# A change to a kernel

A Trainium2 kernel in raw Bass for eight cores. Each change is traced through the code before it is run; then its result is given, and at the end why.

## The inputs

From the reference program:

~~~python
kernel_name = 'mk_seq_postln_d2_jaxref_r8_812db2'
~~~

The reference program's inputs, by name, type and shape, before any split over the cores:

~~~text
L0_attn_x: float32 [4, 512, 512]
L0_attn_wq: float32 [512, 4096]
L0_attn_wk: float32 [512, 1024]
L0_attn_wv: float32 [512, 1024]
L0_attn_wo: float32 [4096, 512]
L0_ffn_w12: float32 [1024, 512]
L0_ffn_b12: float32 [1024]
L0_ffn_w3: float32 [512, 512]
L0_ffn_b3: float32 [512]
L1_attn_w_attn: float32 [512, 1536]
L1_attn_b_attn: float32 [1536]
L1_attn_w_proj: float32 [512, 512]
L1_attn_b_proj: float32 [512]
L1_ffn_w12: float32 [1024, 512]
L1_ffn_b12: float32 [1024]
L1_ffn_w3: float32 [512, 512]
L1_ffn_b3: float32 [512]
~~~

## The kernel

This version passes the check below. Parts that the changes do not touch are left out, as marked.

~~~python
import numpy as np
import concourse.bass as bass
from concourse import mybir
from contextlib import ExitStack
P = 128
CORES = 8
BATCH, SEQ, HID = 4, 512, 512
SHARE = CORES // BATCH
TT = SEQ // P
HC = HID // P
GROUPS, QH, HD = 8, 4, 128
L0_SCALE = float(HD) ** -0.5
H1, D1 = 32, 16
CH = HID // P
HPC = P // D1
PAIRS = HPC // 2
PR = 2 * D1
PV = 64
GR = 4
# ... lines 20 to 37 left out
def build(nc, x, xT, weights, b12, b12_rows, battn, bias_rows, rope, mask0, rel, ident, headscale, out):
# ... lines 39 to 41 left out
    with ctx:
# ... lines 43 to 49 left out
        xn = sb("xn", [P, TT, HID])
# ... lines 51 to 54 left out
        v_hl = sb("v_hl", [P, 2, 2, TT, P], f32r)
        v1 = sb("v1", [P, TT, HID + PV - D1])
        pT_hl = sb("pT_hl", [P, 2, 2, 7 * P], f32r)
        aT_h = sb("aT_h", [P, 4, SEQ], f32r)
        aT_l = sb("aT_l", [P, 4, SEQ], f32r)
# ... lines 60 to 79 left out
        pT_h, pT_l = pT_hl[:, 0], pT_hl[:, 1]
# ... lines 81 to 93 left out
        k1 = ((aT_h[:, 0:2, OWN:SEQ], aT_l[:, 0:2, OWN:SEQ]),
              tuple(pT_all[:, a:a + SEQ].rearrange("p (a k) -> p a k", a=2) for a in (2048, 2048 + SEQ)))
        q1_h, q1_l = aT_h[:, 2:4, OWN:SEQ], aT_l[:, 2:4, OWN:SEQ]
        k_stack = tuple(b[:, :, :, :].rearrange("p l b k -> p (l b) k") for b in (k_hl, q_hl))
        q_stack = (v_hl[:, :, :, :, :].rearrange("p b l (e t) d -> p (b l) e (t d)", e=2),
                   pT_all[:, 0:2048].rearrange("p (r e q) -> p r e q", r=PAIRS, e=2))
        bank = [ctx.enter_context(nc.psum_tensor(f"bank{i}", [P, 512], f32)) for i in range(8)]
        A, S, T, O = bank[0:2], bank[2:4], bank[4:6], bank[6:8]
# ... lines 102 to 124 left out
        s_a_free = [sem(f"proj_bank_free{i}") for i in range(2)]
# ... lines 126 to 129 left out
        s_o = [sem(f"out_bank_full{i}") for i in range(2)]
        s_o_free = [sem(f"out_bank_free{i}") for i in range(2)]
# ... lines 132 to 144 left out
        s_pT = sem("pT_ready")
        s_aT_h = sem("aT_high_done")
        s_aT = sem("aT_ready")
# ... lines 148 to 194 left out
        HALF_TILES = ((0, 1), (2, 3))
        OWN_TILES = (0, 2)
        LN_TILES = (*HALF_TILES, *HALF_TILES, (0,), (2,), OWN_TILES)
        LN_DONE = (0, 2, 4, 6, 8, 9, 10)
        TRANSPOSES = ((0, (0, 1), 0), (1, (2, 3), 256), (2, (0, 1), 0), (3, (2, 3), 256))
        FFNS = ((1, 0, (0, 1)), (2, 256, (2, 3)))
# ... lines 201 to 203 left out
        XT_BANK, UP_BANK, GT_BANK, DOWN_BANK = ((PJ, O[0]), T), bank[1:3], ((PJ, bank[0]), T), O
        def after(eng, s, count):
            if count > 0:
                eng.wait_ge(s, count)
# ... lines 208 to 212 left out
        def split_parts(name, i):
            key, off = slot_of(name)
            half = LOADS[LOAD_NO[name]][2] // 2
            return key, slice(off + i * half, off + (i + 1) * half), stage[:, i, 0:half]
# ... lines 217 to 224 left out
        LAST_UNIT = UNITS - CU
# ... lines 226 to 228 left out
        def heads_of(u):
            if u >= LAST_UNIT + PAIRS:
                return [(LAST_HEAD + u - LAST_UNIT - PAIRS, 1, slice(0, YK))]
            if u >= LAST_UNIT:
                return [(LAST_HEAD + 2 * (u - LAST_UNIT) + e, 0, slice(e * XK, (e + 1) * XK)) for e in range(2)]
            H, j = 2 * (u // 3), u % 3
            if j == 1:
                return [(H + e, 0, slice(e * XK, (e + 1) * XK)) for e in range(2)]
            return [(H + j // 2, 1, slice(0, YK))]
        block = ctx.enter_context(nc.Block())
        @block.sync
        def _(sp):
            def load_half(name, i):
                m = LOAD_NO[name]
                cols = LOADS[m][2] // 2
                after(sp, s_split[i], m)
# ... lines 245 to 248 left out
            def load_bias(k, used):
                after(sp, s_biased, used)
                sp.dma_start(bias_t[:, :], bias_rows[k]).then_inc(s_bias, 16)
            def stack(c):
                def move(dst, src, r):
                    for i, part in enumerate(src):
                        to, rows = slice(PR * i, PR * (i + 1)), slice(PR * r, PR * (r + 1))
                        sp.dma_start(word(dst[to, r]), word(part[rows, :, :])).then_inc(s1_stack[c % 2][r], 16)
                k_h1, k_l1 = k1[c % 2]
                sp.wait_ge(s1_k, c + 1)
                after(sp, s1_s, CU * (c - 1))
                keys = k_stack[c % 2].rearrange("p r (a k) -> p r a k", a=2)
                ahead = 1 if c < 2 else PAIRS
                for r in range(ahead):
                    move(keys, (k_h1, k_l1, k_h1), r)
                sp.wait_ge(s1_q, 2 * c + 2)
                for r in range(PAIRS):
                    move(q_stack[c % 2], (q1_h, q1_h, q1_l), r)
                    if r + ahead < PAIRS:
                        move(keys, (k_h1, k_l1, k_h1), r + ahead)
# ... lines 269 to 277 left out
            for dst, src in ((cos_t, rope[0]), (sin_t, rope[1]), (mask_t, mask0)):
                sp.dma_start(dst, src).then_inc(s_rope, 16)
# ... lines 280 to 283 left out
            for dst, src in ((headscale_t[:, :, :], headscale), (battn_t[:, :], battn), (b12_t[:, :], b12)):
                sp.dma_start(dst, src).then_inc(s_const, 16)
# ... lines 286 to 309 left out
        def _(pool):
            highs = [0]
            def split(name):
                m = LOAD_NO[name]
                for i in range(2):
                    key, part, src = split_parts(name, i)
                    pool.wait_ge(s_stage[i], 16 * m + 16)
                    pool.sem_inc(s_seen["pool"], 1)
                    for a in range(part.start, part.stop, 256):
                        piece, raw = slice(a, a + 256), src[:, a - part.start:a - part.start + 256]
# ... lines 320 to 322 left out
                        last = nc.gpsimd.tensor_tensor(w_l[key][:, piece], raw, word(w_h[key][:, piece]), ALU.subtract)
# ... lines 324 to 334 left out
            for name, _, _ in LOADS[EARLY:LOAD_NO["query1"]]:
                if name[0] in "kqo" and name[-1] in "234567" and len(name) <= 3:
# ... lines 337 to 341 left out
                    else:
                        pool.wait_ge(s_o[1], 4 * g + 4)
                elif name in ("up0a", "up0b"):
                    pool.wait_ge(s_a[1], 3 * (LAST - (name == "up0a")) + 3)
                elif name == "down0":
                    pool.wait_ge(s_o[1], 4 * (LAST - 1) + 4)
                elif name == "key1":
                    pool.wait_ge(s_a[0], 3 * LAST + 2)
                elif name == "value1":
                    add_bias(0, 2, (0, 1))
                    pool.wait_ge(s_wo_last, TT)
# ... lines 353 to 362 left out
            pool.wait_ge(s1_vproj, TT)
# ... lines 364 to 370 left out
        def three(out_ap, ah, al, bh, bl, first=True, last=True, skip=False):
            nc.tensor.matmul(out_ap, ah, bh, start=first, stop=False, skip_group_check=skip)
            nc.tensor.matmul(out_ap, ah, bl, start=False, stop=False, skip_group_check=skip)
            return nc.tensor.matmul(out_ap, al, bh, start=False, stop=last, skip_group_check=skip)
        def project(out_ap, name, width, col, moving, each=None, chunks=range(HC)):
            key, off = slot_of(name)
            for c in chunks:
# ... lines 378 to 380 left out
                last = three(out_ap, w_h[key][:, a:a + P], w_l[key][:, a:a + P],
# ... lines 382 to 387 left out
        def down(out_ap, name, lo, chunks=range(4)):
            key, _ = slot_of(name)
            for c in chunks:
                last = three(out_ap, aT_h[:, c, lo:lo + P], aT_l[:, c, lo:lo + P],
                             w_h[key][:, c * 512:(c + 1) * 512], w_l[key][:, c * 512:(c + 1) * 512],
                             c == 0, c == 3)
            return last
        Q_BANK = ((1, 0), (1, 1), (0, 2), (1, 2))
        def k_bank(n):
            return O[1] if n == 1 else A[0]
        T_BLOCKS = [[(0, 0), (1, 0), (1, 1), (2, 1)], [(2, 2), (3, 2), (3, 3)]]
        @block.tensor
        def _(pe):
# ... lines 401 to 403 left out
            def transpose_x(ev):
                ln, tiles, _ = TRANSPOSES[ev]
                after(pe, s_xT, 2 * ev)
                for i, t in enumerate(tiles):
                    pe.wait_ge(s_ln, LN_DONE[ln] + i + 1)
                    for c in range(HC):
                        at = (c % 2) * 256 + i * P
                        last = nc.tensor.transpose(T[c // 2][:, at:at + P], xn[:, t, c * P:(c + 1) * P], ident_t[:, :])
# ... lines 412 to 417 left out
                return each
            def project_early(out_ap, name, width, moving, ev):
                w, _ = slot_of(name)
                for c in range(HC):
                    if c % 2 == 0:
                        pe.wait_ge(s_tr_h, 2 * ev + c // 2 + 1)
                    a = slice(c * width, c * width + P)
                    nc.tensor.matmul(out_ap, w_h[w][:, a], moving(xT_h, c), start=c == 0, stop=False)
                    nc.tensor.matmul(out_ap, w_l[w][:, a], moving(xT_h, c), start=False, stop=False)
                for c in range(HC):
                    xT_chunk(ev)(c)
                    nc.tensor.matmul(out_ap, w_h[w][:, c * width:c * width + P], moving(xT_l, c), start=False,
                                     stop=c == HC - 1)
            def l0_step(n):
                front, back = n < GROUPS, n > 0
                n1, p, pb = n - 1, n % 2, (n - 1) % 2
                def x_chunk(c):
                    pe.wait_ge(s_x0, c + 1)
                    pe.wait_ge(s_split[c // 2], 1)
                def q_chunk(c):
                    pe.wait_ge(s_split[c // 2], 2)
                def k(n):
                    if n > 0:
                        weights_ready(f"kv{n}")
                    if n != 1:
                        after(pe, s_a_free[0], 3 * n)
                    project(k_bank(n)[:, :], f"kv{n}", 256, 0, all_tokens, x_chunk if n == 0 else None).then_inc(s_a[0], 1)
                def v(n):
                    after(pe, s_a_free[0], 3 * n + (n != 1))
                    project(A[0][:, :], f"kv{n}", 256, P, all_tokens).then_inc(s_a[0], 1)
                def q(n, h):
                    if h == 0 and n > 0:
                        weights_ready(f"q{n}")
                    b, use = Q_BANK[h]
                    after(pe, s_a_free[b], 3 * n + use)
                    project(A[b][:, :], f"q{n}", 512, h * P, all_tokens, q_chunk if n == h == 0 else None) \
                        .then_inc(s_a[b], 1)
                def scores(h):
                    pe.wait_ge(s_q, 4 * n + h + 1)
                    if h == 0:
                        pe.wait_ge(s_k, n + 1)
                    for i in range(TT):
                        if i % 2 == 0:
                            after(pe, s_s_free[i // 2], 4 * n + h)
                        lo = P if i == 0 else 0
                        k0 = (i - 1) * P + lo
                        last = three(S[i // 2][:, (i % 2) * 256 + lo:(i % 2) * 256 + 256],
                                     q_h[:, h % 2, i * P:(i + 1) * P], q_l[:, h % 2, i * P:(i + 1) * P],
                                     k_h[:, p, k0:(i + 1) * P], k_l[:, p, k0:(i + 1) * P])
                        if i % 2 == 1:
                            last.then_inc(s_s[i // 2], 1)
                def transposes(n, h):
                    if n == 0 and h == 0:
                        pe.wait_ge(s_ident, 16)
                    pe.wait_ge(s_p, 4 * n + h + 1)
                    for b in range(2):
                        after(pe, s_t_free[b], (5 * n + h + (h > 0)) if b == 0 else (4 * n + h))
                        for k, (i, j) in enumerate(T_BLOCKS[b]):
                            c0 = (j - i + 1) * P
                            last = nc.tensor.transpose(T[b][:, k * P:(k + 1) * P],
                                                       probs[:, h % 2, i, c0:c0 + P], ident_t[:, :])
                        last.then_inc(s_t[b], 1)
                def v_transposes():
                    pe.wait_ge(s_vT, n + 1)
                    after(pe, s_t_free[0], 5 * n + 1)
                    for t in range(TT):
# ... lines 484 to 517 stand in the diff
                def wo_chunk(c):
                    if c == 0:
                        weights_ready(f"o{n1}")
                        for b in range(2):
                            pe.wait_ge(s_a_free[b], 3 * GROUPS)
                            pe.wait_ge(s_s_free[b], 4 * GROUPS)
                    for t in HALF_TILES[0]:
# ... lines 525 to 557 stand in the diff
                    scores(1)
                    if not back:
                        q(n, 3)
                    transposes(n, 0)
                    if not back:
                        k(1)
                if back and front:
                    wo_tile(1)
                if front:
                    if back:
                        q(n, 3)
                    v_transposes()
                    scores(2)
                    if not back:
                        q(1, 0)
                if back and front:
                    wo_tile(2)
                if front:
                    transposes(n, 1)
                if back and n < LAST:
                    wo_tile(3)
                if front:
                    scores(3)
# ... lines 581 to 587 stand in the diff
            def ffn_up(f, ms):
                needed, lo, _ = FFNS[f]
                def tokens(part, c):
                    return part[:, c, lo:lo + 256]
                for m in ms:
                    name = f"up0{'ab'[m // 2]}"
                    if f == 0 and m % 2 == 0:
                        weights_ready(name)
                    after(pe, s_g, 4 * (f - 1) + m + 1)
                    if m == 0:
                        project_early(bank[m][:, 0:256], name, 512, tokens, needed - 1)
                    else:
                        project(bank[m][:, 0:256], name, 512, (m % 2) * P, tokens)
                    project(bank[m][:, 256:512], name, 512, 256 + (m % 2) * P, tokens).then_inc(s_up, 1)
            def ffn_down(f, chunks):
                _, lo, _ = FFNS[f]
                if f == chunks[0] == 0:
                    weights_ready("down0")
                after(pe, s_added, f)
                for c in chunks:
                    pe.wait_ge(s_gT, 4 * f + c + 1)
                    for i in range(2):
                        last = down(O[i][:, :], "down0", lo + i * P, (c,))
                        if c == 3:
                            last.then_inc(s_down, 1)
            def l1_values(t):
                if t == 0:
                    weights_ready("value1")
                for c in range(HC):
                    if t == 0:
                        xT_chunk(2)(c)
                    last = three(bank[V_BANK[t]][:, :], xT_h[:, c, t * P:(t + 1) * P], xT_l[:, c, t * P:(t + 1) * P],
                                 w_h["o1"][:, c * 512:(c + 1) * 512], w_l["o1"][:, c * 512:(c + 1) * 512],
                                 c == 0, c == HC - 1)
                last.then_inc(s1_vproj, 1)
            def l1_first_keys(c, half):
                if c == 0 and half == 0:
                    weights_ready("key1")
                tokens = slice(half * 256, half * 256 + 256)
                last = project(K_BANK[c][:, tokens], "key1", 512, c * P, lambda part, k: part[:, k, tokens],
                               xT_chunk(3) if half else None)
                if half:
                    last.then_inc(s1_kproj, 1)
            def l1_keys(c, chunks):
                if chunks[0] == 0:
                    pe.wait_ge(s1_qraw, c)
                    after(pe, s1_aT, c - 2)
                last = project(K_BANK[c][:, :], "key1", 512, c * P, all_tokens, chunks=chunks)
                if chunks[-1] == HC - 1:
                    last.then_inc(s1_kproj, 1)
            def l1_queries(c, chunks):
                if chunks[0] == 0:
                    if c == 0:
                        weights_ready("query1")
                        pe.wait_ge(s1_v, 2)
                    elif c > 1:
                        pe.wait_ge(s1_k, c + 1)
                last = project(Q_BANK1[c][:, 0:OWN].rearrange("p (y a s) -> p y a s", y=2, a=2), "query1", 512, c * P,
                               own_tokens, chunks=chunks)
                if chunks[-1] == HC - 1:
                    last.then_inc(s1_qproj, 1)
            def l1_scores(u):
                c = u // CU
                r = heads_of(u)[0][0] % HPC // 2
                if u % 3 == 0 or LAST_UNIT <= u < LAST_UNIT + PAIRS:
                    pe.wait_ge(s1_stack[c % 2][r], 96 * (c // 2 + 1))
                if u == 0:
                    pe.wait_ge(s1_v, 1)
                after(pe, s1_masked, u - 2)
# ... lines 657 to 661 left out
            def l1_transposes(u):
                pe.wait_ge(s1_exp, u + 1)
                after(pe, s1_pT[u % 2], u // 2)
# ... lines 665 to 670 left out
            def l1_pv(u):
                pe.wait_ge(s1_pT[u % 2], u // 2 + 1)
                if u == 0:
                    pe.wait_ge(s1_v, TT)
                g = u // GU if u < LAST_UNIT else GROUPS1 - 2 + (u >= LAST_UNIT + PAIRS)
                if g == 0 or u == group_end(g - 1):
                    after(pe, s1_nat, g - 1)
                for H, which, cols in heads_of(u):
                    to = (which * GR + H % GR if u < LAST_UNIT else H % HPC) * PV
                    keys = 4 if which else 2
                    for j in range(keys):
                        at = cols.start + j * P
                        last = nc.tensor.matmul(O[g % 2][:, to:to + PV], pT1[:, u % 3, at:at + P],
                                                v1[:, j, H * D1:H * D1 + PV], start=j == 0, stop=j == keys - 1)
# ... lines 685 to 700 left out
            def l1_proj(i, chunks):
                for c in chunks:
# ... lines 703 to 710 left out
                    last = down(PROJ_BANK[i][:, :], "proj1", i * P, (c,))
# ... lines 712 to 725 left out
            def own_up(i, half, parts=(0, 1)):
# ... lines 727 to 731 left out
                after(pe, s2_add, (half + 1) * i)
                out_ap, tokens = UP_BANK[half][:, :], slice(i * P, (i + 1) * P)
                for c, part in [(c, part) for part in parts for c in range(HC)]:
                    weights = slice(c * 512, (c + 1) * 512)
# ... lines 736 to 752 left out
            def own_down(i, chunks):
# ... lines 754 to 756 left out
                for c in chunks:
                    if c % 2 == 0:
                        pe.wait_ge(s2_gT, 2 * i + c // 2 + 1)
                    last = down(DOWN_BANK[i][:, :], "down1", i * P, (c,))
# ... lines 761 to 805 left out
                        l1_proj(0, range(CH))
                if k >= 8 and c + 2 < CH:
                    l1_keys(c + 2, range(k - 8, k - 7))
            l1_pv(UNITS - 2)
            l1_pv(UNITS - 1)
            l1_proj(1, (0,))
            l1_last_out_transposes(1)
            own_transposes(0)
            l1_proj(1, range(1, CH))
            own_up(0, 0)
            own_up(0, 1, (0,))
            own_transposes(1)
            own_up(0, 1, (1,))
            own_up(1, 0)
            own_gated_transposes(0, 0)
            own_gated_transposes(0, 1)
            own_up(1, 1)
            own_down(0, range(2))
            own_gated_transposes(1, 0)
            own_down(0, range(2, HC))
            own_gated_transposes(1, 1)
            own_down(1, range(HC))
        @block.scalar
        def _(act):
            def copy(dst, src):
                return nc.scalar.activation(dst, src, ACT.Copy)
            def transpose_x(ev):
                lo = TRANSPOSES[ev][2]
                for b in range(2):
                    act.wait_ge(s_tr, 2 * ev + b + 1)
                    copy(xT_h[:, 2 * b:2 * b + 2, lo:lo + 256], T[b][:, :].rearrange("p (c s) -> p c s", c=2)) \
                        .then_inc(s_tr_h, 1)
            def l0_step(n):
                front, back = n < GROUPS, n > 0
                n1, p = n - 1, n % 2
                def swap(n, item):
                    b, use = (0, 0) if item == 0 else Q_BANK[item - 1]
                    sbuf = item % 2
                    sidx = (3 * n + item // 2) if sbuf == 0 else (2 * n + item // 2)
                    src = k_bank(n) if item == 0 else A[b]
                    act.wait_ge(s_a[b], 3 * n + use + 1)
                    after(act, s_swap_free[sbuf], sidx)
                    copy(work[0:64, sbuf, :], src[64:128, :])
                    copy(work[64:128, sbuf, :], src[0:64, :]).then_inc(s_swap[sbuf], 1)
                def high(n, item):
                    dst = k_h[:, n % 2, :] if item == 0 else q_h[:, (item - 1) % 2, :]
                    act.wait_ge(s_rot, 5 * n + item + 1)
                    copy(dst, work[:, 2 + item % 2, :]).then_inc(s_rot_h, 1)
                def v_copy():
                    act.wait_ge(s_a[0], 3 * n + 2)
                    copy(work[:, 4, :], A[0][:, :]).then_inc(s_vT, 1)
                    act.wait_ge(s_vT, n + 1)
                    act.sem_inc(s_a_free[0], 1)
                def exps(h):
                    for i in range(TT):
                        lo = P if i == 0 else 0
                        act.wait_ge(s_masked, 16 * n + 4 * h + i + 1)
                        col = (h % 2) * 4 + i
                        nc.scalar.activation(probs[:, h % 2, i, lo:256], probs[:, h % 2, i, lo:256], ACT.Exp,
                                             bias=negmax[:, col:col + 1], scale=-1.0,
                                             accum_out=sums[:, col:col + 1]).then_inc(s_exp, 1)
                def pT_high(n, h):
                    for b in range(2):
                        act.wait_ge(s_t[b], (5 * n + 1 + h + (h > 0)) if b == 0 else (4 * n + h + 1))
                        w = len(T_BLOCKS[b]) * P
                        copy(pT_h[:, h % 2, b * 512:b * 512 + w], T[b][:, 0:w]).then_inc(s_pT_h, 1)
# ... lines 872 to 898 stand in the diff
                    swap(n, 3)
                    high(n, 3)
                    pT_high(n, 0)
                    exps(1)
                    swap(n, 4)
                    v_high()
                    high(n, 4)
                    exps(2)
                    if n == 0:
                        swap(1, 0)
                    pT_high(n, 1)
                    exps(3)
                    if n == 0:
                        high(1, 0)
                    aT_high(n, 0)
                    pT_high(n, 2)
            def ffn_tanh(f, m):
                act.wait_ge(s_up, 4 * f + m + 1)
                after(act, s_g, 4 * f + m - 1)
                nc.scalar.activation(work[:, m % 2, 0:256], bank[m][:, 0:256], ACT.Tanh, scale=0.5,
                                     bias=hb12_t[:, m:m + 1]).then_inc(s_tanh, 1)
            def gated_high(f, m):
                lo = FFNS[f][1]
                act.wait_ge(s_g, 4 * f + m + 1)
                copy(aT_h[:, m, lo:lo + 256], work[:, 2 + m % 2, 0:256]).then_inc(s_g_h, 1)
            def gather_own(i):
                act.wait_ge(s_tr, 2 * (2 + i) + 2)
                t = OWN_TILES[i]
                copy(xn[64:P, t, :], xn[64:P, t + 1, :]).then_inc(s1_own, 1)
            def l1_k_high(c):
                for r in range(PAIRS):
                    after(act, s1_stack[c % 2][r], 96 * (c // 2))
                act.wait_ge(s1_kproj, c + 1)
                nc.scalar.activation(k1[c % 2][0], K_BANK[c][:, :].rearrange("p (a k) -> p a k", a=2), ACT.Identity,
                                     bias=battn_t[:, CH + c:CH + c + 1]).then_inc(s1_kh, 1)
            def l1_q_raw(c):
                act.wait_ge(s1_qproj, c + 1)
                after(act, s1_q, 2 * c)
                nc.scalar.activation(q_raw, Q_BANK1[c][:, 0:OWN], ACT.Identity,
                                     bias=battn_t[:, c:c + 1]).then_inc(s1_qraw, 1)
            def l1_q_high(c):
                for r in range(PAIRS):
                    after(act, s1_stack[(c - 1) % 2][r], 96 * ((c + 1) // 2))
                act.wait_ge(s1_qraw, c + 1)
                for e in range(2):
                    nc.scalar.activation(q1_h[:, e, :], q_raw, ACT.Copy, scale=headscale_t[:, c, e:e + 1]) \
                        .then_inc(s1_qh, 1)
            def l1_exp(u):
                act.wait_ge(s1_masked, u + 1)
                for H, which, cols in heads_of(u):
                    nm = (u % RING) * 2 + H % 2
                    pr = probs1[:, u % RING, cols]
                    last = nc.scalar.activation(pr, pr, ACT.Exp, bias=negmax[:, nm:nm + 1], scale=-1.0,
                                                accum_out=sums1[:, which, H:H + 1])
                last.then_inc(s1_exp, 1)
            def l1_pT(u):
                act.wait_ge(s1_t, u + 1)
                after(act, s1_pv, u - 2)
                copy(pT1[:, u % 3, :], T[0][:, :]).then_inc(s1_pT[0], 1)
            def l1_aT_high(c):
                act.wait_ge(s1_natT, c + 1)
                copy(aT_h[:, c, 0:OWN], PJ[:, OWN:2 * OWN]).then_inc(s1_aT_h, 1)
            def l1_last_aT_high(i):
                act.wait_ge(s1_natT, CH + i)
                copy(aT_h[:, CH - 1, i * P:(i + 1) * P], LAST_OUT_BANK[i][:, 0:P]).then_inc(s1_aT_h, 1)
            def own_xT_high(i):
                for b in range(2):
                    act.wait_ge(s2_tr, 2 * i + b + 1)
                    copy(xT_h[:, 2 * b:2 * b + 2, i * P:(i + 1) * P],
# ... lines 968 to 972 left out
            def own_gated_high(i, half):
                act.wait_ge(s2_gtr, 2 * i + half + 1)
                copy(aT_h[:, 2 * half:2 * half + 2, i * P:(i + 1) * P],
                     GT_BANK[i][half][:, 0:256].rearrange("p (c s) -> p c s", c=2)).then_inc(s2_g_h, 1)
            def first_weights_high(name, i):
                key, part, src = split_parts(name, i)
                act.wait_ge(s_stage[i], 16 * LOAD_NO[name] + 16)
                copy(w_h[key][:, part], src).then_inc(s_high0, 1)
            def x_high(c):
                act.wait_ge(s_xraw[c], 16)
                copy(xT_h[:, c, :], x_raw[:, c, :]).then_inc(s_x0_h, 1)
# ... lines 984 to 1045 left out
        def _(dve):
# ... lines 1047 to 1049 left out
                ins.then_inc(c_dve, 1)
                dve.wait_ge(c_dve, count[0])
            def low(dst, src, high):
                return nc.vector.tensor_tensor(dst, src, word(high), ALU.subtract)
            def transpose_x(ev):
                lo = TRANSPOSES[ev][2]
                for b in range(2):
                    dve.wait_ge(s_tr_h, 2 * ev + b + 1)
                    low(xT_l[:, 2 * b:2 * b + 2, lo:lo + 256], T[b][:, :].rearrange("p (c s) -> p c s", c=2),
                        xT_h[:, 2 * b:2 * b + 2, lo:lo + 256]).then_inc(s_xT, 1)
            def l0_step(n):
                front, back = n < GROUPS, n > 0
                n1, p = n - 1, n % 2
                def rotate(n, item):
                    b = 0 if item == 0 else Q_BANK[item - 1][0]
                    sbuf = item % 2
                    sidx = (3 * n + item // 2) if sbuf == 0 else (2 * n + item // 2)
                    rot = work[:, 2 + item % 2, :]
                    dve.wait_ge(s_swap[sbuf], sidx + 1)
                    src = k_bank(n) if item == 0 else A[b]
                    nc.vector.tensor_tensor(rot, src[:, :], cos_t, ALU.mult).then_inc(s_a_free[b], 1)
                    link(nc.vector.tensor_tensor(work[:, sbuf, :], work[:, sbuf, :], sin_t, ALU.mult))
                    nc.vector.tensor_tensor(rot, rot, work[:, sbuf, :], ALU.add).then_inc(s_rot, 1)
                    dve.wait_ge(s_rot, 5 * n + item + 1)
                    dve.sem_inc(s_swap_free[sbuf], 1)
                def rot_low(n, item):
                    dve.wait_ge(s_rot_h, 5 * n + item + 1)
                    rot = work[:, 2 + item % 2, :]
                    if item == 0:
                        low(k_l[:, n % 2, :], rot, k_h[:, n % 2, :]).then_inc(s_k, 1)
                    else:
                        q = (item - 1) % 2
                        low(q_l[:, q, :], rot, q_h[:, q, :]).then_inc(s_q, 1)
                def mask(h):
                    for i in range(TT):
                        lo = P if i == 0 else 0
                        col = (h % 2) * 4 + i
                        if i % 2 == 0:
                            dve.wait_ge(s_s[i // 2], 4 * n + h + 1)
                            dve.sem_inc(s_seen["dve"], 1)
                        nc.vector.tensor_tensor_reduce(
                            out=probs[:, h % 2, i, lo:256], in0=S[i // 2][:, (i % 2) * 256 + lo:(i % 2) * 256 + 256],
                            in1=mask_t[:, i % 2, lo:256], scale=-L0_SCALE, scalar=BIG, op0=ALU.add, op1=ALU.min,
                            accum_out=negmax[:, col:col + 1]).then_inc(s_masked, 1)
                        if i % 2 == 1:
                            dve.wait_ge(s_masked, 16 * n + 4 * h + i + 1)
                            dve.sem_inc(s_s_free[i // 2], 1)
                def normalise(h):
                    c0 = (h % 2) * 4
                    dve.wait_ge(s_exp, 16 * n + 4 * h + 4)
                    link(nc.vector.reciprocal(recips[:, c0:c0 + 4], sums[:, c0:c0 + 4]))
                    for i in range(TT):
                        lo = P if i == 0 else 0
                        pr = probs[:, h % 2, i, lo:256]
                        last = nc.vector.tensor_scalar(pr, pr, recips[:, c0 + i:c0 + i + 1], None, ALU.mult)
                    last.then_inc(s_p, 1)
                def pT_low(n, h):
                    for b in range(2):
                        w = len(T_BLOCKS[b]) * P
                        seg = slice(b * 512, b * 512 + w)
                        dve.wait_ge(s_pT_h, 8 * n + 2 * h + b + 1)
                        low(pT_l[:, h % 2, seg], T[b][:, 0:w], pT_h[:, h % 2, seg]).then_inc(s_t_free[b], 1)
                    dve.wait_ge(s_t_free[1], 4 * n + h + 1)
                    dve.sem_inc(s_pT, 1)
                def v_low():
                    dve.wait_ge(s_v_h, n + 1)
                    low(v_hl[:, p, 1, :, :], T[0][:, :].rearrange("p (t d) -> p t d", d=P),
# ... lines 1117 to 1127 stand in the diff
                    if n1 == LAST:
                        dve.wait_ge(s_wo_last, t + 1)
                        nc.vector.tensor_tensor(xn[:, t, :], bank[t][:, :], xn[:, t, :], ALU.add).then_inc(s_whole, 1)
                        return
                    dve.wait_ge(s_o[t % 2], 4 * n1 + 3 + t // 2)
                    nc.vector.tensor_tensor(xn[:, t, :], O[t % 2][:, :], xn[:, t, :], ALU.add) \
                        .then_inc(s_o_free[t % 2], 1)
# ... lines 1135 to 1154 stand in the diff
                    normalise(0)
                    rotate(n, 3)
                    mask(1)
                    rot_low(n, 3)
                    pT_low(n, 0)
                if back:
                    accumulate(0)
                if front:
                    normalise(1)
                if back:
                    accumulate(1)
                if front:
                    rotate(n, 4)
                    v_low()
                    rot_low(n, 4)
                    mask(2)
                    normalise(2)
                else:
                    dve.wait_ge(s_whole, 2)
                    layernorm(0)
                if back:
                    accumulate(2)
                if front:
                    pT_low(n, 1)
                if back and n != LAST:
                    accumulate(3)
                if front:
                    mask(3)
                if n == LAST:
                    accumulate(3)
                if n == 0:
                    rotate(1, 0)
                if front:
                    normalise(3)
                    if n == 0:
                        rot_low(1, 0)
                    aT_low(n, 0)
                    pT_low(n, 2)
            def ln_tile_stats(k, t):
                link(nc.vector.bn_stats(stats[:, k, :], xn[:, t, :]))
                link(nc.vector.bn_aggr(meanvar[:, k, :], stats[:, k, :]))
            def ln_stats(ln):
                for i, t in enumerate(LN_TILES[ln]):
                    ln_tile_stats(ln_slot(ln, i), t)
            def ln_slot(ln, i):
                return OWN_TILES.index(LN_TILES[ln][i]) if len(LN_TILES[ln]) == 1 else i
            def ln_rsqrt(ln, steps):
                cols = slice(ln_slot(ln, 0), ln_slot(ln, 0) + len(LN_TILES[ln]))
                var, y, z = (newton[:, k, cols] for k in range(3))
                for step in steps:
                    if step == 0:
                        link(nc.vector.tensor_scalar(var, meanvar[:, cols, 1], EPS, None, ALU.add))
                        link(nc.vector.tensor_scalar(y.bitcast(i32), var.bitcast(i32), 1, None, ALU.logical_shift_right))
                        link(nc.vector.tensor_scalar(y.bitcast(i32), y.bitcast(i32), -1.0, RSQRT_MAGIC, ALU.mult, ALU.add))
                    else:
                        link(nc.vector.tensor_tensor(z, y, y, ALU.mult))
                        link(nc.vector.scalar_tensor_tensor(z, z, -0.5, var, ALU.mult, ALU.mult))
                        link(nc.vector.scalar_tensor_tensor(y, z, 1.5, y, ALU.add, ALU.mult))
            def ln_apply(ln):
                for i, t in enumerate(LN_TILES[ln]):
                    k = ln_slot(ln, i)
                    nc.vector.tensor_scalar(xn[:, t, :], xn[:, t, :], meanvar[:, k, 0:1], newton[:, 1, k:k + 1],
                                            ALU.subtract, ALU.mult).then_inc(s_ln, 1)
            def layernorm(ln):
                ln_stats(ln)
                ln_rsqrt(ln, range(4))
                ln_apply(ln)
# ... lines 1222 to 1228 left out
            def gated_low(f, m):
                lo = FFNS[f][1]
                dve.wait_ge(s_g_h, 4 * f + m + 1)
                low(aT_l[:, m, lo:lo + 256], work[:, 2 + m % 2, 0:256], aT_h[:, m, lo:lo + 256]).then_inc(s_gT, 1)
            def ffn_residual(f):
                _, _, tiles = FFNS[f]
                dve.wait_ge(s_biased, 2 * f + 2)
                for i, t in enumerate(tiles):
                    dve.wait_ge(s_down, 2 * f + i + 1)
                    last = nc.vector.tensor_tensor(xn[:, t, :], O[i][:, :], xn[:, t, :], ALU.add)
# ... lines 1239 to 1255 left out
            def l1_mask(u):
                after(dve, s1_t, u - RING + 1)
                dve.wait_ge(s1_s, u + 1)
                dve.sem_inc(s_seen["dve"], 1)
# ... lines 1260 to 1266 left out
            def l1_pT(u):
                dve.wait_ge(s1_t, u + 1)
                after(dve, s1_pv, u - 2)
                nc.vector.tensor_copy(pT1[:, u % 3, :], T[1][:, :]).then_inc(s1_pT[1], 1)
            def l1_normalise(g):
                if g < GROUPS1 - 2:
                    which, per, heads = slice(0, 2), GR, slice(g * GR, (g + 1) * GR)
                else:
                    i = g - (GROUPS1 - 2)
                    which, per, heads = slice(i, i + 1), HPC, slice(LAST_HEAD, H1)
# ... lines 1277 to 1280 left out
                nc.vector.tensor_tensor(
                    nat[:, which, heads.start * D1:heads.stop * D1].rearrange("p w (h d) -> p w h d", d=D1),
                    O[g % 2][:, :].rearrange("p (w h d) -> p w h d", w=w, h=per)[:, :, :, 0:D1],
                    recips1[:, which, heads].unsqueeze(3).to_broadcast([P, w, per, D1]), ALU.mult).then_inc(s1_nat, 1)
            def l1_last_aT_low(i):
                dve.wait_ge(s1_aT_h, CH + i)
                low(aT_l[:, CH - 1, i * P:(i + 1) * P], LAST_OUT_BANK[i][:, 0:P],
                    aT_h[:, CH - 1, i * P:(i + 1) * P]).then_inc(s1_aT, 1)
            def l1_aT_low(c):
                dve.wait_ge(s1_aT_h, c + 1)
                low(aT_l[:, c, 0:OWN], PJ[:, OWN:2 * OWN], aT_h[:, c, 0:OWN]).then_inc(s1_aT, 1)
# ... lines 1292 to 1296 left out
            def own_xT_low(i):
                for b in range(2):
                    dve.wait_ge(s2_tr_h, 2 * i + b + 1)
                    cols = slice(i * P, (i + 1) * P)
                    low(xT_l[:, 2 * b:2 * b + 2, cols],
# ... lines 1302 to 1314 left out
            def own_gated_low(i, half):
                dve.wait_ge(s2_g_h, 2 * i + half + 1)
                dst = (slice(None), slice(2 * half, 2 * half + 2), slice(i * P, (i + 1) * P))
                low(aT_l[dst], GT_BANK[i][half][:, 0:256].rearrange("p (c s) -> p c s", c=2), aT_h[dst]).then_inc(s2_gT, 1)
# ... lines 1319 to 1324 left out
            def first_weights_low(name, i):
                key, part, src = split_parts(name, i)
                dve.wait_ge(s_high0, 2 * LOAD_NO[name] + i + 1)
                low(w_l[key][:, part], src, w_h[key][:, part]).then_inc(s_split[i], 1)
            def x_low(c):
                dve.wait_ge(s_x0_h, c + 1)
                low(xT_l[:, c, :], x_raw[:, c, :], xT_h[:, c, :]).then_inc(s_x0, 1)
# ... lines 1332 to 1345 left out
            dve.wait_ge(s_whole, TT)
# ... lines 1347 to 1426 left out
def token_order(share):
    own, other = np.arange(64) + 64 * share, np.arange(64) + 64 * (1 - share)
    local = [np.concatenate([own, other]), np.concatenate([other, own])]
    return local, np.concatenate([t * P + local[t % 2] for t in range(TT)])
def own_positions(order):
    return [np.concatenate([order[t * P:t * P + 64], order[(t + 1) * P + 64:(t + 2) * P]]) for t in (0, 2)]
def position_tables(share):
# ... lines 1434 to 1441 left out
        before = np.where(local[1 - parity][None, :] > q, 0.0, -BIG)
# ... lines 1443 to 1445 left out
    for q, keys in zip(own_positions(order), (XK, YK)):
        r = order[None, :keys] - q[:, None]
# ... lines 1448 to 1450 left out
def kernel(**inputs):
# ... lines 1452 to 1459 left out
    gq = QH * HD
# ... lines 1461 to 1464 left out
    for n in range(LAYERS):
# ... lines 1466 to 1469 left out
        weights[f"down{n}"] = slab(g[f"L{n}_ffn_w3"].T)
# ... lines 1471 to 1486 left out
    for core in range(CORES):
# ... lines 1488 to 1490 left out
        maps.append({**shared, **position_tables(share),
                     "x": np.ascontiguousarray(xb.reshape(TT, P, HID).transpose(1, 0, 2)),
# ... lines 1493 to 1500 left out
    for core in range(CORES):
# ... lines 1502 to 1505 left out
~~~

## The check

Each version is built for the chip and then run in the instruction-level simulator with its race detector on. The run must end, and the outputs must be finite and agree with the reference within bounds. A version can fail by a data race, a semaphore race, a deadlock, NaN or inf, wrong values, a read of memory that it has not written, or a refusal by the build. The simulator fills memory that was never written with NaN and refuses most reads of bytes that still belong to an earlier tile.

## Change 1, to the kernel above

~~~diff
--- before.py
+++ after.py
@@ -484,34 +484,38 @@
                         last = nc.tensor.transpose(T[0][:, t * P:(t + 1) * P], work[:, 4, t * P:(t + 1) * P],
                                                    ident_t[:, :])
                     last.then_inc(s_t[0], 1)
-                def pv(n, h):
-                    b, p = h % 2, n % 2
-                    pe.wait_ge(s_pT, 4 * n + h + 1)
-                    if h == 0:
+                def pv_pair(n, a):
+                    p = n % 2
+                    pe.wait_ge(s_pT, 4 * n + 2 * a + 2)
+                    if a == 0:
                         pe.wait_ge(s_v, n + 1)
-                    after(pe, s_o_free[b], 4 * n + h // 2)
-                    for j in range(TT):
-                        w = 2 * P if j < 3 else P
-                        seg = slice(j * 2 * P, j * 2 * P + w)
-                        last = three(O[b][:, j * P:j * P + w], v_hl[:, p, 0, j, :], v_hl[:, p, 1, j, :],
-                                     pT_h[:, h % 2, seg], pT_l[:, h % 2, seg], j == 0, j == 3, skip=True)
-                    last.then_inc(s_o[b], 1)
+                    def keys(b, j, lo, w, first, last):
+                        to = O[b][:, :].rearrange("p (e q) -> p e q", e=2)[:, :, lo:lo + w]
+                        at = j * 2 * P + (P if j == b == 1 else 0)
+                        seg = slice(at, at + w)
+                        return three(to, v_hl[:, p, 0, j, :], v_hl[:, p, 1, j, :],
+                                     pT_h[:, 0:2, seg], pT_l[:, 0:2, seg], first, last)
+                    after(pe, s_o_free[0], 4 * n + a)
+                    keys(0, 0, 0, 2 * P, True, False)
+                    keys(0, 1, P, P, False, True).then_inc(s_o[0], 1)
+                    after(pe, s_o_free[1], 4 * n + a)
+                    if n == a == 0:
+                        pe.wait_ge(s_a_free[0], 3 + 1)
+                    keys(1, 2, 0, 2 * P, True, False)
+                    keys(1, 1, 0, P, False, False)
+                    keys(1, 3, P, P, False, True).then_inc(s_o[1], 1)
                 def wo_tile(t):
                     b = t % 2
                     if t == 0:
                         weights_ready(f"o{n1}")
-                        pe.wait_ge(s_aT, 4 * n1 + 3)
+                    if t % 2 == 0:
+                        pe.wait_ge(s_aT, 4 * n1 + 3 + t // 2)
                     after(pe, s_o_free[b], 4 * n1 + 2 + t // 2)
-                    if t == 0:
-                        down(O[b][:, :], f"o{n1}", 0, range(3))
-                        pe.wait_ge(s_aT, 4 * n1 + 4)
-                        down(O[b][:, :], f"o{n1}", 0, (3,)).then_inc(s_o[b], 1)
-                    else:
-                        down(O[b][:, :], f"o{n1}", t * P).then_inc(s_o[b], 1)
+                    down(O[b][:, :], f"o{n1}", t * P).then_inc(s_o[b], 1)
                 def wo_last(t, chunks):
                     for c in chunks:
-                        if t == 0:
-                            pe.wait_ge(s_aT, 4 * n1 + c + 1)
+                        if c % 2 == 0 and t % 2 == 0:
+                            pe.wait_ge(s_aT, 4 * n1 + c + t // 2 + 1)
                         last = down(bank[t][:, :], f"o{n1}", t * P, (c,))
                     if chunks[-1] == HC - 1:
                         last.then_inc(s_wo_last, 1)
@@ -525,33 +529,29 @@
                         wo_last(t, (c,))
                 if front and n != 1:
                     k(n)
-                if n == 1:
-                    pe.wait_ge(s_a_free[0], 3 + 1)
-                if back:
-                    pv(n1, 1)
                 if front and n != 1:
                     q(n, 0)
                 if back:
                     transposes(n1, 3)
-                    if not front:
-                        wo_chunk(0)
-                    pv(n1, 2)
                 if front and n != 1:
                     v(n)
                 if front:
                     q(n, 1)
                 if back:
                     if not front:
+                        wo_chunk(0)
                         wo_chunk(1)
-                    pv(n1, 3)
+                    pv_pair(n1, 1)
                 if front:
                     scores(0)
                     q(n, 2)
                 if back and not front:
+                    for t in HALF_TILES[1]:
+                        wo_last(t, (0, 1))
                     wo_chunk(2)
                     wo_chunk(3)
                     for t in HALF_TILES[1]:
-                        wo_last(t, range(QH))
+                        wo_last(t, (2, 3))
                 elif back:
                     wo_tile(0)
                 if front:
@@ -581,7 +581,7 @@
                 if n == LAST:
                     wo_tile(3)
                 if front:
-                    pv(n, 0)
+                    pv_pair(n, 0)
                     if not back:
                         v(1)
                     transposes(n, 2)
@@ -872,27 +872,25 @@
                 def v_high():
                     act.wait_ge(s_t[0], 5 * n + 2)
                     copy(v_hl[:, p, 0, :, :], T[0][:, :].rearrange("p (t d) -> p t d", d=P)).then_inc(s_v_h, 1)
-                def aT_high(n, h):
-                    act.wait_ge(s_o[h % 2], 4 * n + h // 2 + 1)
-                    copy(aT_h[:, h, :], O[h % 2][:, :]).then_inc(s_aT_h, 1)
+                def aT_high(n, a):
+                    for b in range(2):
+                        act.wait_ge(s_o[b], 4 * n + a + 1)
+                        copy(aT_h[:, 2 * a:2 * a + 2, 256 * b:256 * b + 256],
+                             O[b][:, :].rearrange("p (e q) -> p e q", e=2)).then_inc(s_aT_h, 1)
                 if front and n != 1:
                     swap(n, 0)
                     high(n, 0)
-                if back:
-                    aT_high(n1, 1)
                 if front:
                     swap(n, 1)
                 if back:
                     pT_high(n1, 3)
                 if front:
                     high(n, 1)
-                if back:
-                    aT_high(n1, 2)
                 if front:
                     v_copy()
                     swap(n, 2)
                 if back:
-                    aT_high(n1, 3)
+                    aT_high(n1, 1)
                 if front:
                     high(n, 2)
                     exps(0)
@@ -1117,11 +1115,14 @@
                         v_hl[:, p, 0, :, :]).then_inc(s_v, 1)
                     dve.wait_ge(s_v, n + 1)
                     dve.sem_inc(s_t_free[0], 1)
-                def aT_low(n, h):
-                    dve.wait_ge(s_aT_h, 4 * n + h + 1)
-                    low(aT_l[:, h, :], O[h % 2][:, :], aT_h[:, h, :]).then_inc(s_aT, 1)
-                    dve.wait_ge(s_aT, 4 * n + h + 1)
-                    dve.sem_inc(s_o_free[h % 2], 1)
+                def aT_low(n, a):
+                    for b in range(2):
+                        done = 4 * n + 2 * a + b + 1
+                        dst = (slice(None), slice(2 * a, 2 * a + 2), slice(256 * b, 256 * b + 256))
+                        dve.wait_ge(s_aT_h, done)
+                        low(aT_l[dst], O[b][:, :].rearrange("p (e q) -> p e q", e=2), aT_h[dst]).then_inc(s_aT, 1)
+                        dve.wait_ge(s_aT, done)
+                        dve.sem_inc(s_o_free[b], 1)
                 def accumulate(t):
                     if n1 == 0 and t == 0:
                         dve.wait_ge(s_x, 16)
@@ -1135,20 +1136,15 @@
                 if front and n != 1:
                     rotate(n, 0)
                     rot_low(n, 0)
-                if back:
-                    aT_low(n1, 1)
                 if front:
                     rotate(n, 1)
                 if back:
                     pT_low(n1, 3)
                 if front:
                     rot_low(n, 1)
-                if back:
-                    aT_low(n1, 2)
-                if front:
                     rotate(n, 2)
                 if back:
-                    aT_low(n1, 3)
+                    aT_low(n1, 1)
                 if front:
                     rot_low(n, 2)
                     mask(0)
~~~

### Trace

1. The diff, hunk by hunk.
 - PE `pv` becomes `pv_pair(n, a)`: heads 2a and 2a+1 together. O[b] now holds query half b of both heads instead of one head. It touches O[0], O[1], `pT_h/pT_l` slots 0:2, `v_hl`, `s_pT`, `s_v`, `s_o`, `s_o_free`, `s_a_free[0]`; `skip=True` is gone.
 - `wo_tile` and `wo_last` get new `s_aT` thresholds.
 - PE step order: three `pv` calls become one `pv_pair(n1, 1)` after `q(n, 1)`. The n == 1 wait on `s_a_free[0]` moves into `pv_pair(0, 0)`. Last-step chunks are reordered over banks 0..3.
 - PE step end: `pv(n, 0)` becomes `pv_pair(n, 0)`.
 - ACT: `aT_high(n, a)` does two copies, over [2 heads, 256 tokens], and its calls are regrouped.
 - DVE: `aT_low(n, a)` likewise, with calls regrouped.

2. Block indices. T_BLOCKS fills pT as (q0,k0),(q1,k0),(q1,k1),(q2,k1),(q2,k2),(q3,k2),(q3,k3) at columns 0,128,...,768.
 - `keys(0,0,0,2P)`: at=0, blocks q0k0 and q1k0 into queries 0 and 1.
 - `keys(0,1,P,P)`: j==b==1 is false, at=256, q1k1 into the second 128 columns.
 - `keys(1,2,0,2P)`: at=512, q2k2 and q3k2.
 - `keys(1,1,0,P)`: at=256+128=384, q2k1 into the first 128.
 - `keys(1,3,P,P)`: at=768, q3k3 into the second 128.
 All seven blocks are used once, each at its own query. Output [P,2,w] matches moving [P,2,w]; the largest is 2*256=512 columns, one bank of fp32, which is within the matmul limit.

3. Accumulation bits. Does a partial write lose a sum? The only start per bank is the first matmul of `keys(0,0,...)` or `keys(1,2,...)`, and it covers all 512 columns. Later ones have start=False and add to bits already set, as the Trainium skill's PSUM page states for a matmul without `first_mm`. The numbers are right. The stop flag lands on only half the columns, now without the group-check bypass. On the chip, `last_mm` has no effect. How the group check treats a stop on a sub-range is not shown. The group starts once over the full bank and ends once before any other start there, so no printed line makes it malformed. A small doubt remains.

4. pT lifetime. `pv_pair(n,0)` waits `s_pT` 4n+2, which `pT_low(n,1)` reaches. On PE, `transposes(n,1)` precedes it; on DVE, `pT_low(n,1)` precedes mask(3). Could `pT_high(n,2)` overwrite slot 0 while the pair reads it? It waits `s_t` from `transposes(n,2)`, issued after `pv_pair(n,0)`, and matmuls complete in program order. `pT_high(n1,3)` writes slot 1 after `transposes(n1,3)`, again after `pv_pair(n1,0)`. `pT_high(n,0)` follows `transposes(n,0)`, which is after `pv_pair(n1,1)`. Closed.

5. O[1] in step 0. `k_bank(1)` is O[1], and `k(1)` writes it in step 0 while `pv_pair(0,0)` now also writes it there. Are the K values consumed first? `if n == a == 0: pe.wait_ge(s_a_free[0], 3 + 1)` precedes `keys(1,2,...)`. Increments on `s_a_free[0]`: rotate(0,0), v_copy(0), rotate(0,3) give 3; the fourth is rotate(1,0), on the multiply that reads O[1] after waiting `s_swap[0]` for both ACT copies. `v(1)` is issued after the pair, so its `v_copy` cannot supply the fourth. Both readers are finished before the write.

6. Does that wait close a cycle? rotate(1,0) on DVE stands behind mask(3), which needs scores(3), earlier on PE. It also needs swap(1,0) on ACT, behind exps(2), needing `k(1)`, also earlier on PE. swap(1,0) needs `s_swap_free[0]` at 3: rotates 0,2,4 of n=0, all earlier on DVE. `aT_low(0,0)` comes after rotate(1,0) and rot_low(1,0), whose `high(1,0)` stands before `aT_high(0,0)`. No cycle.

7. Counts for `s_o` and `s_o_free`. For each group and bank: pair 0 gives 4n+1, pair 1 gives 4n+2, and, except in the last group, the two wo tiles give 4n+3 and 4n+4. `aT_high(n,a)` waits 4n+a+1: n=0,a=0 gives 1; n=3,a=1 gives 14; n=7,a=1 gives 30, all matching. Accumulate still waits 4n1+3+t//2. `pv_pair(n,0)` waits `s_o_free[1]` at 4n, given by accumulate(3) of n-1; at n=7 PE runs scores(3), wo_tile(3), pair, and DVE runs mask(3), accumulate(3). It is reachable. The pool's `s_o[1]` at 4g+4 still means wo tile 3 of g.

8. `s_aT` thresholds. `done = 4n+2a+b+1`: pair 0 gives +1,+2; pair 1 gives +3 (tokens 0..255) and +4 (256..511). wo_tile(0) waits +3, and tile 1 follows it; tile 2 waits +4, and tile 3 follows. O[1] for wo_tile(1) waits `s_o_free[1]` 4n1+2, raised after `aT_low(n1,1)` b=1. For the last group, wo_last: c=0,t=0 waits +1; c=0,t=2 waits +2; c=2,t=0 waits +3; c=2,t=2 waits +4. Odd c and odd t follow on PE. Each matches the head pair and token half read.

9. Overwriting of aT. `aT_high(n,0)` waits for `pv_pair(n,0)`, issued after wo_tile(3) of n-1 on either branch, so the old readers are finished. `aT_high(n,1)` writes heads 2 and 3 later still. Closed.

10. Steady-state deadlock, n=3. PE: k, q0, transposes(2,3), v, q1, pair(2,1), scores(0). ACT: swap0, high0, swap1, pT_high(2,3), high1, v_copy, swap2, aT_high(2,1), high2. DVE: rotate0, rot_low0, rotate1, pT_low(2,3), rot_low1, rotate2, aT_low(2,1), rot_low2. The pair waits pT_low(2,3), needing pT_high(2,3), needing the transposes: all earlier. swap2 needs q1, which needs rotate1. aT_high waits only PE. rot_low2 waits high2, which waits rotate2. It runs through. For n=1, k, q0 and v were issued in step 0, and the remainder is the same.

11. Last step, n=8. wo_chunk(0) waits A free 24, S free 32 and `s_aT` 29, all reached by DVE's step 7. Banks 0..3 each start at c=0 and stop at c=3. `s_wo_last` rises in order t=0,1,2,3, since wo_chunk(3) precedes tiles 2 and 3; accumulate(t) waits t+1.

12. Bank collisions. While ACT reads O[1] for b=1, DVE may read O[0], a different bank. DVE reads O[b] only after the `s_aT_h` count of that copy. In `pv_pair` and `wo_tile`, PE rewrites O[b] only after `s_o_free[b]`, apart from the write of O[1] by `pv_pair(0,0)` in step 5. The low subtract has one PSUM input, which is legal for VectorE. `v_hl` slot n%2 is rewritten in step n, after `pv_pair(n-2,1)` of step n-1.

13. Weighing. No race, wrong index or cycle was found. The riskiest new access is the write of O[1] by `pv_pair(0,0)`, closed by `pe.wait_ge(s_a_free[0], 3 + 1)`. What remains is the group check on a partial stop, which the printed lines do not settle. The forecast is a pass.

Verdict before the run: it passes the check (chance of passing: 85 in 100).

### Result

The version passed the check. It also gave the right result on a Trainium2 chip.

## Why change 1 passed

A near version failed with a data race:

~~~text
PsumBankConflict: PSUM bank conflict (core 0): DVE READ(bank7) and the earlier PE WRITE(bank7) both use PSUM bank 7, partitions 0-31, and nothing orders them: the earlier instruction is PE instruction #170 and engine DVE is only synchronized with PE instructions through #162.
Prior Instruction I-1392 :  PE Matmult out=[dt.float32@bank7_set:[[512, 128], [1, 512]]] in=[dt.float32r@pT_hl_set+2304:[[3584, 128], [896, 2], [1, 256]], dt.float32r@v_hl_set+256:[[2048, 128], [1, 128]]] start_tensor_calc=False stop_tensor_calc=False tile_size=(128, 128) tile_position=(0, 0) 
[cut]
~~~

From that version to this one:

~~~diff
--- before.py
+++ after.py
@@ -492,6 +492,6 @@
                     def keys(b, j, lo, w, first, last):
                         to = O[b][:, :].rearrange("p (e q) -> p e q", e=2)[:, :, lo:lo + w]
-                        seg = slice(j * 2 * P + (P if j == 1 and b == 1 else 0), None)
-                        seg = slice(seg.start, seg.start + w)
+                        at = j * 2 * P + (P if j == b == 1 else 0)
+                        seg = slice(at, at + w)
                         return three(to, v_hl[:, p, 0, j, :], v_hl[:, p, 1, j, :],
                                      pT_h[:, 0:2, seg], pT_l[:, 0:2, seg], first, last)
@@ -500,4 +500,6 @@
                     keys(0, 1, P, P, False, True).then_inc(s_o[0], 1)
                     after(pe, s_o_free[1], 4 * n + a)
+                    if n == a == 0:
+                        pe.wait_ge(s_a_free[0], 3 + 1)
                     keys(1, 2, 0, 2 * P, True, False)
                     keys(1, 1, 0, P, False, False)
@@ -528,6 +530,4 @@
                 if front and n != 1:
                     k(n)
-                if n == 1:
-                    pe.wait_ge(s_a_free[0], 3 + 1)
                 if front and n != 1:
                     q(n, 0)
~~~

The change merges heads into `pv_pair`, so in step 0 the pair already writes `O[1]`. That bank also holds the raw keys of the next group, because `k_bank(1)` is `O[1]` and `k(1)` is issued before `pv_pair(0, 0)`. `swap(1, 0)` on ACT and the cosine multiply in `rotate(1, 0)` on DVE must read it first.

`after(pe, s_o_free[1], 4 * n + a)` gives no protection at n = a = 0, since `after` skips a count of 0. What protects the bank is `if n == a == 0: pe.wait_ge(s_a_free[0], 3 + 1)`. The three earlier counts on `s_a_free[0]` come from `rotate(0, 0)`, `v_copy` and `rotate(0, 3)`. The fourth is the multiply that reads `O[1]`, and `rotate` starts it only after ACT's second copy.

The near version kept this wait in step 1, after the write. Its message shows that: a PE matmul writes bank7 with moving operand `pT_hl_set+2304`, in two runs of 256 columns. 2304 = 1792 + 512, the low half at column 512, which is `keys(1, 2, 0, 2 * P, True, False)`. DVE then reads bank7 unordered. Counting the printed PE calls of step 0, with 12 matmuls per `project` or `scores`, #162 is the last matmul of `scores(3)` and #170 is the second of `keys(1, 2, 0, 2 * P, True, False)`. DVE is synchronized through #162 by `mask(3)`, and its next PSUM read after `mask(3)` is the multiply in `rotate(1, 0)`. The skill's PSUM page and the detector both require such cross-engine accesses to one bank and quadrant to be ordered.

The trace in hindsight. The forecast was right. Step 5 decided it: it named the `O[1]` overlap, counted `s_a_free[0]` to four and showed that both readers finish first. Step 6 showed that the moved wait closes no cycle.

The doubt in step 3 about the group check, with the stop on only half of the bank's columns and no `skip=True`, is settled by the version passing the check. Steps 7, 10 and 11 rest partly on left-out lines, such as the body of `weights_ready` and the loops that call `l0_step`; the step order itself is printed, in the kernel and the diff together.

To carry over. When merged work starts writing a PSUM bank one step earlier, list every other use of that bank under another name, and move the wait that protected its readers in front of the new first write, recounting its value from zero.
